# Two-phase raw Bass graph-attention layer with residual and layer norm: packed bf16/fp16 weights, masks and words shared by ACT, DVE and Pool

A Trainium2 kernel in raw Bass, reviewed for correctness before it was run.

## The reference

~~~python
import numpy as np
import jax
import jax.numpy as jnp
def _softmax(x, axis=-1):
    return jax.nn.softmax(x, axis=axis)
def _gelu(x):
    return jax.nn.gelu(x, approximate=True)
def _silu(x):
    return jax.nn.silu(x)
def _sigmoid(x):
    return jax.nn.sigmoid(x)
def _layernorm(x, axis=-1, eps=1e-5):
    m = jnp.mean(x, axis=axis, keepdims=True)
    v = jnp.var(x, axis=axis, keepdims=True)
    return (x - m) / jnp.sqrt(v + eps)
def _scatter_add(tgt, idx, src, axis=0):
    return tgt.at[idx].add(src)
def _segment_sum(src, seg, n):
    return jax.ops.segment_sum(src, seg, n)
kernel_name = 'mk_adj_resnorm_d1_adj_512_245d84'
def setup_inputs(seed: int = 0):
    np.random.seed(seed)
    _w = jnp.asarray
    def _rec_inputs():
        import jax
        import jax.numpy as jnp
        _gk = jax.random.key(seed)
        x = -0.0005963 + 1.001 * jax.random.normal(jax.random.fold_in(_gk, 1), (6144, 512), jnp.float32)
        _a = jax.random.bernoulli(jax.random.fold_in(_gk, 2), 0.00130208, (6144, 6144))
        _a = jnp.logical_or(_a, jnp.swapaxes(_a, -1, -2))
        _a = jnp.logical_or(_a, jnp.eye(6144, dtype=bool))
        adj = _a.astype(jnp.int32)
        return x, adj
    x, adj = _rec_inputs()
    def _L0_gnn_setup():
        import jax, jax.numpy as jnp
        import numpy as np
        N = 6144
        IN_F = 512
        H = 8
        DH = 64
        ALPHA = 0.2
        NEG = -1000000000.0
        key = jax.random.key(seed)
        k1, k2, k3, k4, k5 = jax.random.split(key, 5)
        x = jax.random.normal(k1, (N, IN_F), dtype=jnp.float32)
        adj = jax.random.randint(k2, (N, N), 0, 2, dtype=jnp.int32)
        W = jax.random.normal(k3, (H * DH, IN_F), dtype=jnp.float32) * (2.0 / (IN_F + H * DH)) ** 0.5
        b = jnp.zeros((H * DH,), dtype=jnp.float32)
        aw = jax.random.normal(k4, (H, DH, 2), dtype=jnp.float32) * (2.0 / (DH + 2)) ** 0.5
        return {'x': x, 'adj': adj, 'W': W, 'b': b, 'aw': aw}
    _L0_gnn_all = _L0_gnn_setup()
    _L0_gnn_in = {k: v for k, v in _L0_gnn_all.items() if k in ('W', 'b', 'aw', )}
    del _L0_gnn_all
    return {
        "x": x,
        "adj": adj,
        "L0_gnn_W": _L0_gnn_in["W"],
        "L0_gnn_b": _L0_gnn_in["b"],
        "L0_gnn_aw": _L0_gnn_in["aw"],
    }
def reference(x, adj, L0_gnn_W, L0_gnn_b, L0_gnn_aw):
    import jax
    import jax.numpy as jnp
    def _L0_gnn_ref(x, adj, W, b, aw):
        import jax, jax.numpy as jnp
        import numpy as np
        N = 6144
        IN_F = 512
        H = 8
        DH = 64
        ALPHA = 0.2
        NEG = -1000000000.0
        h = (x @ W.T + b).reshape(N, H, DH).transpose(1, 0, 2)
        a = jnp.einsum('hnd,hdk->hnk', h, aw)
        scores = jax.nn.leaky_relu(a[:, :, 0][:, :, None] + a[:, :, 1][:, None, :], ALPHA)
        mask = (adj > 0)[None, :, :]
        scores = jnp.where(mask, scores, NEG)
        p = jax.nn.softmax(scores, axis=2)
        p = jnp.where(mask, p, 0.0)
        out = jnp.einsum('hij,hjd->hid', p, h)
        out = out.transpose(1, 0, 2).reshape(N, H * DH)
        return out
    x = _layernorm(x + _L0_gnn_ref(x, adj, L0_gnn_W, L0_gnn_b, L0_gnn_aw), axis=-1)
    return x
_drawn_inputs = setup_inputs
def setup_inputs(seed=0):
    import zlib
    import numpy as np
    out = dict(_drawn_inputs(seed))
    spreads = {'L0_gnn_b': (0.0, 0.1)}
    factors = {}
    for name, (base, spread) in spreads.items():
        noise = np.random.default_rng([zlib.crc32(name.encode()), seed]).standard_normal(out[name].shape)
        drawn = base * np.exp(spread * noise) if base else spread * noise
        out[name] = jnp.asarray(drawn.astype(out[name].dtype))
    for name, factor in factors.items():
        out[name] = (out[name] * factor).astype(out[name].dtype)
    return out
~~~

## The kernel

A first version; none has passed the check yet.

The kernel computes an eight-head graph attention over 6144 nodes, adds the residual and normalises each row. Phase one projects x, builds `s`, `r` and `g` so that the softmax weight becomes `g_j * max(r_j, s_i)`, packs `s` and `r` each as a bf16 lead and an fp16 rest in one 32-bit word, and stores values as fp16 pairs. Phase two runs 48 frames (6 chunks of 1024 rows by 8 heads): DVE, or ACT with Pool, builds masked words in eight slots and PE accumulates both halves in PSUM. Scaling, residual, norm and next-chunk masks are interleaved with the following frames.

~~~python
from contextlib import ExitStack
import concourse.bass as bass
from concourse import mybir
N, F_IN, HEADS, DH = 6144, 512, 8, 64
F_OUT = HEADS * DH
P = 128
TILES = N // P
KB = F_IN // P
CHUNK = 1024
CHUNKS = N // CHUNK
CT = CHUNK // P
COL = DH + 1
PAIR = 2 * COL
PER_BANK = 512 // PAIR
BANKS = -(-CT // PER_BANK)
GROUP = 8
GROUPS = TILES // GROUP
POOL_FIRST, POOL_REST = (7,), (3, 7)
DVE_FIRST = tuple(k for k in range(GROUP) if k not in POOL_FIRST)
DVE_REST = tuple(k for k in range(GROUP) if k not in POOL_REST)
POOL_FRAME = len(POOL_FIRST) + (GROUPS - 1) * len(POOL_REST)
DVE_FRAME = TILES - POOL_FRAME
MASKS_AT = ((0,), (1,), (2,), (3, 4), (5, 6), (7,))
HALF_STEP = 100.0
RAW = 2
ALPHA, EPS = 0.2, 1e-5
WORD_SCALE = 2.0 ** 22
PART_SCALE = 2.0 ** 14
LEAST_REST = 4 * 2.0 ** -24
TINY = 1e-30
def count(engine, n):
    return n if isinstance(n, int) else engine.snap(n)
def mask_at(masks, g, k):
    at_k, which = (POOL_REST, 1) if k in POOL_REST else (DVE_REST, 0)
    return at(masks[which], g * len(at_k) + at_k.index(k), slice(None))
def made_before(g, at_first, at_rest, k):
    if isinstance(g, int) and g == 0:
        return at_first.index(k)
    return (g - 1) * len(at_rest) + (len(at_first) + at_rest.index(k))
def at(tensor, *index):
    keys = tuple(bass.ds(i, 1) if not isinstance(i, slice) else i for i in index)
    names = "abcdef"[:len(index)]
    ap = tensor[(slice(None),) + keys]
    return ap.rearrange(f"p {' '.join(names)} -> p ({' '.join(names)})")
def mask_pair(sb, name):
    return (sb(f"mask_bytes_{name}", [P, GROUPS * len(DVE_REST), CHUNK], mybir.dt.uint8),
            sb(f"mask_bf16_{name}", [P, GROUPS * len(POOL_REST), CHUNK], mybir.dt.bfloat16))
def project_block(nc, ctx, t, keep):
    dt, ALU, ACT, AX = mybir.dt, mybir.AluOpType, mybir.ActivationFunctionType, mybir.AxisListType
    f32, f16 = dt.float32, dt.float16
    def sb(name, shape, d=f32):
        return ctx.enter_context(nc.sbuf_tensor(name, shape, d))
    def sem(name):
        return ctx.enter_context(nc.semaphore(name))
    w_t = sb("w_t", [P, KB, F_OUT])
    att_w = sb("att_w", [P, KB, 2 * HEADS])
    bias_col = sb("bias_col", [P, KB])
    bias_row = sb("bias_row", [P, F_OUT])
    w_a = sb("w_a", [P, KB, 2 * HEADS])
    bias_a = sb("bias_a", [1, 2 * HEADS])
    ones = sb("ones", [1, P])
    ident = sb("ident", [P, P])
    XS = 2
    x_t = sb("x_t", [P, XS, KB, P])
    h = sb("h", [P, TILES, F_OUT])
    score = sb("score", [P, TILES, 2 * HEADS])
    h_max = sb("h_max", [P, TILES])
    part_max = sb("part_max", [P, HEADS + 1])
    all_max = sb("all_max", [P, HEADS + 1])
    h_bound = sb("h_bound", [P, 1])
    h_scale = sb("h_scale", [P, 1])
    arg = sb("arg", [P, 2, TILES * HEADS])
    expo = sb("expo", [P, 2, TILES * HEADS])
    lead = sb("lead", [P, 2, TILES * HEADS])
    g = sb("g", [P, TILES, HEADS])
    g_hi = sb("g_hi", [P, TILES, HEADS], f16)
    g_lo = sb("g_lo", [P, TILES, HEADS], f16)
    s_word = sb("s_word", [P, TILES * HEADS])
    s_rows = sb("s_rows", [P, 3, P])
    y = sb("y", [P, 2, F_OUT])
    g_big = y[:, 0, 0:TILES * HEADS].rearrange("p (t h) -> p t h", t=TILES)
    OUT_T = 4
    parts = sb("parts", [P, 2, HEADS, OUT_T, PAIR], f16)
    w_n = (parts[:, :, :, :, :].rearrange("p a h t c -> p (a h t c)")[:, 0:2 * KB * F_IN].bitcast(f32)
           .rearrange("p (fb k) -> p fb k", fb=KB))
    ps_h = [ctx.enter_context(nc.psum_tensor(f"ps_h{k}", [P, F_OUT], f32)) for k in range(2)]
    ps_a = [ctx.enter_context(nc.psum_tensor(f"ps_a{k}", [P, 512], f32)) for k in range(2)]
    ps_w = ctx.enter_context(nc.psum_tensor("ps_w", [P, 512], f32))
    weights_loaded, x_loaded = sem("weights_loaded"), sem("x_loaded")
    consts_set, ident_set = sem("consts_set"), sem("ident_set")
    folded, fold_out = sem("folded"), sem("fold_out")
    projected, h_out, a_out, h_maxed = sem("projected"), sem("h_out"), sem("a_out"), sem("h_maxed")
    maxed, reduced, scale_set = sem("maxed"), sem("reduced"), sem("scale_set")
    args_set, exps_set, words_set = sem("args_set"), sem("exps_set"), sem("words_set")
    leads_set, g_set = sem("leads_set"), sem("g_set")
    rows_turned, rows_out, rows_stored = sem("rows_turned"), sem("rows_out"), sem("rows_stored")
    y_set, hi_set, lo_set = sem("y_set"), sem("hi_set"), sem("lo_set")
    g_placed, parts_stored = sem("g_placed"), sem("parts_stored")
    raw0_loaded, mask0_set, step_set = sem("raw0_loaded"), sem("mask0_set"), sem("step_set")
    x_tiles = t["x_t"].rearrange("(kb k) (t j) -> t k kb j", k=P, j=P)
    adj_tiles = t["adj_t"].rearrange("(t j) i -> t j i", j=P)
    LOADS = 5
    u_view = score[:, :, 0:HEADS]
    v_view = score[:, :, HEADS:2 * HEADS]
    with nc.Block() as block:
        @block.sync
        def _(sp):
            sp.dma_start(w_t[:, :, :], t["w_t"].rearrange("(kb k) f -> k kb f", k=P)).then_inc(weights_loaded, 16)
            sp.dma_start(w_n[:, :, :], t["w_n"].rearrange("(fb f) k -> f fb k", f=P)).then_inc(weights_loaded, 16)
            sp.dma_start(bias_col[:, :], t["b_col"]).then_inc(weights_loaded, 16)
            sp.dma_start(bias_row[:, :], t["b"].broadcast_to([P, F_OUT])).then_inc(weights_loaded, 16)
            sp.dma_start(att_w[:, :, :], t["att_w"].rearrange("(fb f) c -> f fb c", f=P)).then_inc(weights_loaded, 16)
            for k in range(XS):
                sp.dma_start(x_t[:, k, :, :], x_tiles[k]).then_inc(x_loaded, 16)
            with sp.Fori(1, TILES // XS) as n:
                for k in range(XS):
                    sp.wait_ge(projected, n * XS + (k + 1 - XS))
                    sp.dma_start(x_t[:, k, :, :], x_tiles[bass.ds(n * XS + k, 1)].rearrange("o k kb j -> (o k) kb j")
                                 ).then_inc(x_loaded, 16)
            sp.wait_ge(rows_out, 1)
            sp.dma_start(t["s_rows"].rearrange("(a r) j -> r a j", r=P), s_rows[:, :, :]).then_inc(rows_stored, 16)
            with sp.Fori(0, TILES // OUT_T // 2) as n:
                for k in range(2):
                    split, placed = count(sp, (n * 2 + k + 1) * OUT_T), count(sp, n * 4 + 2 * k + 2)
                    sp.wait_ge(x_loaded, 16)
                    sp.wait_ge(lo_set, split)
                    sp.wait_ge(hi_set, split)
                    sp.wait_ge(g_placed, placed)
                    sp.dma_start(
                        t["values"][:, :, bass.ds((n * 2 + k) * OUT_T, OUT_T), :].rearrange("h p t c -> p h (t c)"),
                        parts[:, k, :, :, :].rearrange("p h t c -> p h (t c)")).then_inc(parts_stored, 16)
            sp.wait_ge(rows_stored, 16)
            sp.wait_ge(parts_stored, 16 * TILES // OUT_T)
        @block.gpsimd
        def _(pool):
            nc.gpsimd.memset(keep["step"][:, :], -HALF_STEP).then_inc(step_set, 1)
            nc.gpsimd.memset(ones[:, :], 1.0).then_inc(consts_set, 1)
            nc.gpsimd.memset(ident[:, :], 0.0).then_inc(consts_set, 1)
            pool.wait_ge(consts_set, 2)
            nc.gpsimd.affine_select(out=ident[:, :], in_=ident[:, :], compare_op=ALU.not_equal, fill=1.0,
                                    base=0, pattern=[[-1, P]], channel_multiplier=1).then_inc(ident_set, 1)
            pool.wait_ge(maxed, 2)
            nc.gpsimd.partition_all_reduce(all_max[:, :], part_max[:, :], P, bass.bass_isa.ReduceOp.max
                                           ).then_inc(reduced, 1)
            pool.wait_ge(g_set, 3)
            def place(n, k):
                tiles = bass.ds((n * 2 + k) * OUT_T, OUT_T)
                for col, src in ((DH, g_hi), (COL + DH, g_lo)):
                    nc.gpsimd.tensor_copy(parts[:, k, :, :, col], src[:, tiles, :].rearrange("p t h -> p h t")
                                          ).then_inc(g_placed, 1)
            for k in range(2):
                place(0, k)
            with pool.Fori(1, TILES // OUT_T // 2) as n:
                for k in range(2):
                    pool.wait_ge(parts_stored, (n * 2 + k - 1) * 16)
                    place(n, k)
        @block.scalar
        def _(act):
            act.wait_ge(folded, 1)
            nc.scalar.activation(w_a[:, :, :], ps_w[:, 0:KB * 2 * HEADS].rearrange("p (a c) -> p a c", a=KB),
                                 ACT.Copy).then_inc(fold_out, 1)
            nc.scalar.activation(bias_a[:, :], ps_w[0:1, 256:256 + 2 * HEADS], ACT.Copy).then_inc(fold_out, 1)
            def load_raw(i, k):
                act.dma_start(keep["raw"][:, k, :], adj_tiles[bass.ds(i, 1), :, 0:CHUNK].rearrange("o j i -> (o j) i")
                              ).then_inc(raw0_loaded, 16)
            def make_masks(g, reload):
                for k in range(GROUP):
                    i = g * GROUP + k
                    act.wait_ge(raw0_loaded, i * 16 + 16)
                    nc.scalar.activation(mask_at(keep["mask"][0], g, k), keep["raw"][:, k % RAW, :], ACT.Sigmoid,
                                         bias=keep["step"][:, 0:1], scale=2 * HALF_STEP).then_inc(mask0_set, 1)
                    if reload or k + RAW < GROUP:
                        act.wait_ge(mask0_set, i + 1)
                        load_raw(i + RAW, k % RAW)
            act.wait_ge(step_set, 1)
            for k in range(RAW):
                load_raw(k, k)
            with act.Fori(0, GROUPS - 1) as n:
                make_masks(n, True)
            make_masks(GROUPS - 1, False)
            act.wait_ge(args_set, 2)
            nc.scalar.activation(expo[:, 0, :], arg[:, 0, :], ACT.Exp, scale=ALPHA - 1.0).then_inc(exps_set, 1)
            nc.scalar.activation(expo[:, 1, :].rearrange("p (h t) -> p h t", h=HEADS),
                                 arg[:, 1, :].rearrange("p (t h) -> p h t", h=HEADS), ACT.Exp,
                                 scale=1.0 - ALPHA).then_inc(exps_set, 1)
            nc.scalar.activation(g[:, :, :], arg[:, 1, :].rearrange("p (t h) -> p t h", h=HEADS), ACT.Exp,
                                 scale=ALPHA).then_inc(exps_set, 1)
            act.wait_ge(rows_turned, 1)
            nc.scalar.activation(s_rows[:, :, :], ps_w[:, 0:3 * P].rearrange("p (a j) -> p a j", a=3), ACT.Copy
                                 ).then_inc(rows_out, 1)
            def leading(n, k, kk):
                i = n * 2 * OUT_T + k * OUT_T + kk
                act.wait_ge(y_set, i + 1)
                nc.scalar.activation(parts[:, k, :, kk, 0:DH], y[:, kk % 2, :].rearrange("p (h d) -> p h d", h=HEADS),
                                     ACT.Copy).then_inc(hi_set, 1)
            for k in range(2):
                for kk in range(OUT_T):
                    leading(0, k, kk)
            with act.Fori(1, TILES // OUT_T // 2) as n:
                for k in range(2):
                    act.wait_ge(parts_stored, (n * 2 + k - 1) * 16)
                    for kk in range(OUT_T):
                        leading(n, k, kk)
        @block.vector
        def _(dve):
            def take(i, k):
                dve.wait_ge(projected, i + 1)
                nc.vector.tensor_tensor(at(h, i, slice(None)), ps_h[k][:, :], bias_row[:, :], ALU.add).then_inc(h_out, 1)
                nc.vector.tensor_copy(at(score, i, slice(None)), ps_a[k][:, 0:2 * HEADS]).then_inc(a_out, 1)
                dve.wait_ge(h_out, i + 1)
                nc.vector.tensor_reduce(h_max[:, bass.ds(i, 1)], at(h, i, slice(None)), AX.X, ALU.max,
                                        apply_absolute_value=True).then_inc(h_maxed, 1)
            dve.wait_ge(weights_loaded, 16 * LOADS)
            with dve.Fori(0, TILES // 2) as n:
                for k in range(2):
                    take(n * 2 + k, k)
            dve.wait_ge(a_out, TILES)
            dve.wait_ge(h_maxed, TILES)
            nc.vector.tensor_reduce(part_max[:, 0:HEADS], v_view.rearrange("p t h -> p h t"), AX.X, ALU.max
                                    ).then_inc(maxed, 1)
            nc.vector.tensor_reduce(part_max[:, HEADS:HEADS + 1], h_max[:, :], AX.X, ALU.max).then_inc(maxed, 1)
            dve.wait_ge(reduced, 1)
            v_max = all_max[:, 0:HEADS]
            nc.vector.tensor_tensor(lead[:, 0, :].rearrange("p (c h t) -> p c t h", c=CHUNKS, h=HEADS),
                                    u_view.rearrange("p (c t) h -> p c t h", c=CHUNKS),
                                    v_max.unsqueeze(1).unsqueeze(1).broadcast_to([P, CHUNKS, CT, HEADS]), ALU.add
                                    ).then_inc(scale_set, 1)
            nc.vector.tensor_tensor(arg[:, 1, :].rearrange("p (t h) -> p t h", h=HEADS), v_view,
                                    v_max.unsqueeze(1).broadcast_to([P, TILES, HEADS]), ALU.subtract).then_inc(args_set, 1)
            nc.vector.tensor_scalar(h_bound[:, :], all_max[:, HEADS:HEADS + 1], TINY, None, ALU.max).then_inc(scale_set, 1)
            dve.wait_ge(scale_set, 2)
            nc.vector.tensor_scalar(arg[:, 0, :], lead[:, 0, :], 0.0, None, ALU.max).then_inc(args_set, 1)
            nc.vector.reciprocal(keep["inv_bound"][:, :], h_bound[:, :]).then_inc(scale_set, 1)
            dve.wait_ge(scale_set, 3)
            nc.vector.tensor_scalar(h_scale[:, :], keep["inv_bound"][:, :], PART_SCALE, None, ALU.mult).then_inc(scale_set, 1)
            dve.wait_ge(exps_set, 3)
            words = (s_word, keep["r_word"])
            for a in range(2):
                nc.vector.tensor_scalar(arg[:, a, :], expo[:, a, :], WORD_SCALE, None, ALU.mult).then_inc(words_set, 1)
            nc.vector.tensor_scalar(g_big, g[:, :, :], PART_SCALE, None, ALU.mult).then_inc(g_set, 1)
            dve.wait_ge(words_set, 2)
            HALF = -65536
            for a in range(2):
                for out in (lead[:, a, :], words[a][:, :]):
                    nc.vector.tensor_scalar(out.bitcast(dt.int32), arg[:, a, :].bitcast(dt.int32), HALF, None,
                                            ALU.bitwise_and).then_inc(leads_set, 1)
            dve.wait_ge(g_set, 1)
            nc.vector.tensor_copy(g_hi[:, :, :], g_big).then_inc(g_set, 1)
            dve.wait_ge(leads_set, 4)
            for a in range(2):
                nc.vector.tensor_tensor(expo[:, a, :], arg[:, a, :], lead[:, a, :], ALU.subtract).then_inc(words_set, 1)
            dve.wait_ge(words_set, 4)
            for a in range(2):
                low = words[a][:, :].bitcast(f16).rearrange("p (n two) -> p n two", two=2)[:, :, 0]
                nc.vector.tensor_scalar(low, expo[:, a, :], LEAST_REST, None, ALU.max).then_inc(words_set, 1)
            dve.wait_ge(words_set, 6)
            nc.vector.tensor_scalar(keep["neg_r_word"][:, :], keep["r_word"][:, :], -1.0, None, ALU.mult
                                    ).then_inc(words_set, 1)
            dve.wait_ge(g_set, 2)
            nc.vector.tensor_tensor(g_lo[:, :, :], g_big, g_hi[:, :, :], ALU.subtract).then_inc(g_set, 1)
            dve.wait_ge(scale_set, 4)
            dve.wait_ge(g_set, 3)
            def value(i, k):
                nc.vector.scalar_tensor_tensor(
                    out=y[:, k % 2, :].rearrange("p (h d) -> p h d", h=HEADS),
                    in0=at(h, i, slice(None)).rearrange("p (h d) -> p h d", h=HEADS), scalar=h_scale[:, 0:1],
                    in1=at(g, i, slice(None)).unsqueeze(2).broadcast_to([P, HEADS, DH]),
                    op0=ALU.mult, op1=ALU.mult).then_inc(y_set, 1)
            def remainder(i, k, kk):
                dve.wait_ge(hi_set, i + 1)
                nc.vector.tensor_tensor(parts[:, k, :, kk, COL:COL + DH],
                                        y[:, kk % 2, :].rearrange("p (h d) -> p h d", h=HEADS),
                                        parts[:, k, :, kk, 0:DH], ALU.subtract).then_inc(lo_set, 1)
            def split(n, k):
                base = (n * 2 + k) * OUT_T
                for kk in range(OUT_T + 1):
                    if kk < OUT_T:
                        if kk >= 2:
                            dve.wait_ge(lo_set, base + kk - 1)
                        value(base + kk, kk)
                    if kk:
                        remainder(base + kk - 1, k, kk - 1)
                dve.wait_ge(lo_set, base + OUT_T)
            for k in range(2):
                split(0, k)
            with dve.Fori(1, TILES // OUT_T // 2) as n:
                for k in range(2):
                    split(n, k)
        @block.tensor
        def _(pe):
            pe.wait_ge(weights_loaded, 16 * LOADS)
            pe.wait_ge(consts_set, 2)
            for kb in range(KB):
                for fb in range(KB):
                    nc.tensor.matmul(ps_w[:, kb * 2 * HEADS:(kb + 1) * 2 * HEADS], w_n[:, fb, kb * P:(kb + 1) * P],
                                     att_w[:, fb, :], start=fb == 0, stop=fb == KB - 1)
            for fb in range(KB):
                last = nc.tensor.matmul(ps_w[0:1, 256:256 + 2 * HEADS], bias_col[:, fb:fb + 1], att_w[:, fb, :],
                                        start=fb == 0, stop=fb == KB - 1)
            last.then_inc(folded, 1)
            pe.wait_ge(fold_out, 2)
            def project(i, k, used):
                pe.wait_ge(x_loaded, i * 16 + 16)
                if used:
                    pe.wait_ge(h_out, i - 1)
                    pe.wait_ge(a_out, i - 1)
                for kb in range(KB):
                    nc.tensor.matmul(ps_h[k % 2][:, :], x_t[:, k, kb, :], w_t[:, kb, :], start=kb == 0, stop=kb == KB - 1)
                for kb in range(KB):
                    nc.tensor.matmul(ps_a[k % 2][:, 0:2 * HEADS], x_t[:, k, kb, :], w_a[:, kb, :], start=kb == 0, stop=False)
                nc.tensor.matmul(ps_a[k % 2][:, 0:2 * HEADS], ones[:, :], bias_a[:, :], start=False, stop=True
                                 ).then_inc(projected, 1)
            for k in range(XS):
                project(k, k, k >= 2)
            with pe.Fori(1, TILES // XS) as n:
                for k in range(XS):
                    project(n * XS + k, k, True)
            pe.wait_ge(words_set, 6)
            pe.wait_ge(ident_set, 1)
            for a in range(3):
                last = nc.tensor.transpose(ps_w[:, a * P:(a + 1) * P], s_word[:, a * P:(a + 1) * P], ident[:, :])
            last.then_inc(rows_turned, 1)
def attend_block(nc, ctx, t, keep):
    dt, ALU, ACT = mybir.dt, mybir.AluOpType, mybir.ActivationFunctionType
    f32, f16, bf16 = dt.float32, dt.float16, dt.bfloat16
    def sb(name, shape, d=f32):
        return ctx.enter_context(nc.sbuf_tensor(name, shape, d))
    def sem(name):
        return ctx.enter_context(nc.semaphore(name))
    mask = (keep["mask"][0], mask_pair(sb, "odd"))
    raw, step, r_word, neg_r_word = keep["raw"], keep["step"], keep["r_word"], keep["neg_r_word"]
    s_sb = sb("s_sb", [P, 2, CHUNK])
    word = sb("word", [P, GROUP, CHUNK])
    vals = sb("vals", [P, 2, TILES, PAIR], f16)
    sums = sb("sums", [P, CT, PAIR])
    num = sums[:, :, 0:COL]
    head_out = sums[:, :, 0:DH]
    den = sb("den", [P, CT])
    inv = sb("inv", [P, CT])
    res = sb("res", [P, CT, F_OUT])
    total = sb("total", [P, CT])
    neg_mean = sb("neg_mean", [P, CT])
    square = sb("square", [P, CT])
    std = sb("std", [P, CT])
    rstd = sb("rstd", [P, CT])
    shift = sb("shift", [P, CT])
    eps = sb("eps", [P, 1])
    s_ps = [ctx.enter_context(nc.psum_tensor(f"s_ps{k}", [P, CHUNK], f32)) for k in range(2)]
    junk = ctx.enter_context(nc.psum_tensor("junk", [P, F_OUT], f32))
    acc = [ctx.enter_context(nc.psum_tensor(f"acc{k}", [P, 512], f32)) for k in range(BANKS)]
    def halves(k):
        return (word[:, k, :].bitcast(bf16).rearrange("p (n two) -> p n two", two=2)[:, :, 1],
                word[:, k, :].bitcast(f16).rearrange("p (n two) -> p n two", two=2)[:, :, 0])
    slots_freed = sem("slots_freed")
    dve_words = sem("dve_words")
    excess_set = sem("excess_set")
    maxed = sem("maxed")
    pool_words = sem("pool_words")
    s_loaded = sem("s_loaded")
    s_placed = sem("s_placed")
    vals_loaded = sem("vals_loaded")
    raw_loaded = sem("raw_loaded")
    masks_made = sem("masks_made")
    sums_out = sem("sums_out")
    summed = sem("summed")
    dens_set = sem("dens_set")
    invs_set = sem("invs_set")
    heads_out = sem("heads_out")
    heads_added = sem("heads_added")
    res_loaded = sem("res_loaded")
    eps_set = sem("eps_set")
    totals_set, means_set = sem("totals_set"), sem("means_set")
    squares_set, stds_set = sem("squares_set"), sem("stds_set")
    rstds_set, shifts_set = sem("rstds_set"), sem("shifts_set")
    normed = sem("normed")
    stored = sem("stored")
    adj_tiles = t["adj_t"].rearrange("(t j) i -> t j i", j=P)
    s_frames = t["s_rows"].rearrange("(f t) j -> f (t j)", t=CT)
    x_chunks = t["x"].rearrange("(c t i) f -> c i t f", t=CT, i=P)
    out_chunks = t["out"].rearrange("(c t i) f -> c i t f", t=CT, i=P)
    frames = CHUNKS * HEADS
    def over_frames(engine, frame, first_head_done, chunk_done):
        def chunk(c, odd, first, last):
            frame(c, 0, c * HEADS, odd, 0, follows=not first, masks=False, last=False)
            first_head_done(c, not first)
            with engine.Fori(0, (HEADS - 2) // 2) as n:
                for k in range(2):
                    frame(c, n * 2 + (k + 1), c * HEADS + n * 2 + (k + 1), odd, 1 - k, follows=True,
                          masks=not last, last=False)
            frame(c, HEADS - 1, c * HEADS + HEADS - 1, odd, 1, follows=True, masks=False, last=last)
        chunk(0, 0, True, False)
        with engine.Fori(0, (CHUNKS - 2) // 2) as m:
            for k in range(2):
                chunk(m * 2 + (k + 1), 1 - k, False, False)
        chunk(CHUNKS - 1, 1, False, True)
        chunk_done()
    with nc.Block() as block:
        @block.sync
        def _(sp):
            def load_frame(f, head, slot):
                sp.dma_start(s_sb[:, slot, :], s_frames[bass.ds(f, 1), :].broadcast_to([P, CHUNK])).then_inc(s_loaded, 16)
                sp.dma_start(vals[:, slot, :, :], t["values"][bass.ds(head, 1)].rearrange("o p t c -> (o p) t c")
                             ).then_inc(vals_loaded, 16)
            def frame(c, h, f, odd, h_odd, follows, masks, last):
                if not last:
                    masked, placed, freed = (count(sp, n) for n in (f * POOL_FRAME + 1, f + 1, f * TILES + GROUP))
                    sp.wait_ge(s_loaded, 16)
                    sp.wait_ge(pool_words, masked)
                    sp.wait_ge(s_placed, placed)
                    sp.wait_ge(slots_freed, freed)
                    after = 0 if isinstance(h, int) and h == HEADS - 1 else h + 1
                    load_frame(f + 1, after, 1 - h_odd)
                for k in range(GROUP if masks else 0):
                    j = (h - 1) * GROUP + k
                    sp.wait_ge(masks_made, c * TILES + j + 1)
                    sp.dma_start(raw[:, k % RAW, :],
                                 adj_tiles[bass.ds(j, 1), :, bass.ds((c + 1) * CHUNK, CHUNK)]
                                 .rearrange("o j i -> (o j) i")).then_inc(raw_loaded, 16)
            def store(c):
                sp.wait_ge(normed, (c + 1) * CT)
                sp.dma_start(out_chunks[bass.ds(c, 1)].rearrange("o i t f -> (o i) t f"), res[:, :, :]).then_inc(stored, 16)
            def first_head_done(c, follows):
                if follows:
                    store(c - 1)
                    sp.wait_ge(stored, c * 16)
                sp.dma_start(res[:, :, :], x_chunks[bass.ds(c, 1)].rearrange("o i t f -> (o i) t f")).then_inc(res_loaded, 16)
            load_frame(0, 0, 0)
            over_frames(sp, frame, first_head_done, lambda: store(CHUNKS - 1))
            sp.wait_ge(stored, CHUNKS * 16)
        @block.scalar
        def _(act):
            act.sem_inc(s_placed, 1)
            act.sem_inc(masks_made, RAW)
            act.sem_inc(sums_out, BANKS)
            act.sem_inc(heads_out, 1)
            def place(f, slot):
                act.wait_ge(s_loaded, f * 16 + 16)
                nc.scalar.activation(s_ps[slot][:, :], s_sb[:, slot, :], ACT.Copy).then_inc(s_placed, 1)
            def make_mask(c, h, odd, k):
                act.wait_ge(raw_loaded, (c * TILES + (h - 1) * GROUP + k) * 16 + 16)
                nc.scalar.activation(mask_at(mask[1 - odd], h - 1, k), raw[:, k % RAW, :], ACT.Sigmoid,
                                     bias=step[:, 0:1], scale=2 * HALF_STEP).then_inc(masks_made, 1)
            def unmasked(f, h, h_odd, g, k):
                n = f * POOL_FRAME + made_before(g, POOL_FIRST, POOL_REST, k)
                at_r = bass.ds(h * TILES + g * GROUP + k, 1)
                act.wait_ge(slots_freed, f * TILES + g * GROUP + (k + 1))
                nc.scalar.activation(word[:, k, :], s_sb[:, h_odd, :], ACT.Relu, bias=neg_r_word[:, at_r]
                                     ).then_inc(excess_set, 1)
                act.wait_ge(excess_set, n + 1)
                nc.scalar.activation(word[:, k, :], word[:, k, :], ACT.Identity, bias=r_word[:, at_r]).then_inc(maxed, 1)
            def scale(f):
                act.wait_ge(invs_set, f + 1)
                act.wait_ge(summed, f + 1)
                for k in range(CT):
                    last = nc.scalar.activation(head_out[:, k, :], num[:, k, 0:DH], ACT.Copy, scale=inv[:, k:k + 1])
                last.then_inc(heads_out, 1)
            def norm_stats(c):
                act.wait_ge(heads_added, (c + 1) * HEADS + 1)
                for k in range(CT):
                    act.wait_ge(totals_set, c * CT + k) if not (isinstance(c, int) and c * CT + k == 0) else None
                    nc.scalar.activation(junk[:, :], res[:, k, :], ACT.Identity, accum_out=total[:, k:k + 1]
                                         ).then_inc(totals_set, 1)
                act.wait_ge(totals_set, c * CT + CT)
                nc.scalar.mul(neg_mean[:, :], total[:, :], -1.0 / F_OUT).then_inc(means_set, 1)
                act.wait_ge(means_set, c + 1)
                for k in range(CT):
                    act.wait_ge(squares_set, c * CT + k) if not (isinstance(c, int) and c * CT + k == 0) else None
                    nc.scalar.activation(junk[:, :], res[:, k, :], ACT.Square, bias=neg_mean[:, k:k + 1],
                                         accum_out=square[:, k:k + 1]).then_inc(squares_set, 1)
                act.wait_ge(squares_set, c * CT + CT)
                nc.scalar.activation(std[:, :], square[:, :], ACT.Sqrt, bias=eps[:, 0:1], scale=1.0 / F_OUT
                                     ).then_inc(stds_set, 1)
            def norm_out(c):
                act.wait_ge(rstds_set, c + 1)
                act.wait_ge(shifts_set, c + 1)
                for k in range(CT):
                    nc.scalar.activation(res[:, k, :], res[:, k, :], ACT.Identity, bias=shift[:, k:k + 1],
                                         scale=rstd[:, k:k + 1]).then_inc(normed, 1)
            def frame(c, h, f, odd, h_odd, follows, masks, last):
                first_head = isinstance(h, int) and h == 0
                act.wait_ge(s_loaded, f * 16 + 16)
                for g in range(GROUPS):
                    for k in (POOL_REST if g else POOL_FIRST):
                        unmasked(f, h, h_odd, g, k)
                    if g == 0 and not last:
                        act.wait_ge(dve_words, f * DVE_FRAME + 1)
                        place(f + 1, 1 - h_odd)
                    if g == 0 and masks:
                        act.wait_ge(pool_words, f * POOL_FRAME + 1)
                    if g == 1 and follows:
                        scale(f - 1)
                    if g == 3 and first_head and follows:
                        norm_stats(c - 1)
                    for k in MASKS_AT[g] if masks else ():
                        make_mask(c, h, odd, k)
                act.wait_ge(slots_freed, (f + 1) * TILES + GROUP)
                act.wait_ge(heads_added, f + 1)
                for b in range(BANKS):
                    n = min(PER_BANK, CT - b * PER_BANK)
                    nc.scalar.activation(sums[:, b * PER_BANK:b * PER_BANK + n, :],
                                         acc[b][:, 0:n * PAIR].rearrange("p (t c) -> p t c", t=n), ACT.Copy
                                         ).then_inc(sums_out, 1)
            def first_head_done(c, follows):
                if follows:
                    norm_out(c - 1)
            def chunk_done():
                scale(frames - 1)
                norm_stats(CHUNKS - 1)
                norm_out(CHUNKS - 1)
            act.wait_ge(eps_set, 1)
            place(0, 0)
            over_frames(act, frame, first_head_done, chunk_done)
        @block.vector
        def _(dve):
            dve.sem_inc(dve_words, 1)
            def words(f, h, odd, h_odd, g, ks):
                for k in ks:
                    dve.wait_ge(slots_freed, f * TILES + g * GROUP + (k + 1))
                    nc.vector.scalar_tensor_tensor(
                        out=word[:, k, :], in0=s_ps[h_odd][:, :],
                        scalar=r_word[:, bass.ds(h * TILES + g * GROUP + k, 1)],
                        in1=mask_at(mask[odd], g, k), op0=ALU.max, op1=ALU.mult).then_inc(dve_words, 1)
            def invert(f):
                dve.wait_ge(dens_set, f + 1)
                dve.wait_ge(heads_out, f + 1)
                nc.vector.reciprocal(inv[:, :], den[:, :]).then_inc(invs_set, 1)
            def invert_std(c):
                dve.wait_ge(stds_set, c + 1)
                nc.vector.reciprocal(rstd[:, :], std[:, :]).then_inc(rstds_set, 1)
            def frame(c, h, f, odd, h_odd, follows, masks, last):
                first_head = isinstance(h, int) and h == 0
                if first_head:
                    dve.wait_ge(masks_made, c * TILES + RAW)
                dve.wait_ge(s_placed, f + 2)
                words(f, h, odd, h_odd, 0, DVE_FIRST)
                words(f, h, odd, h_odd, 1, DVE_REST)
                if follows:
                    invert(f - 1)
                with dve.Fori(2, GROUPS - 1) as g:
                    words(f, h, odd, h_odd, g, DVE_REST)
                words(f, h, odd, h_odd, GROUPS - 1, DVE_REST[:4])
                if first_head and follows:
                    invert_std(c - 1)
                words(f, h, odd, h_odd, GROUPS - 1, DVE_REST[4:])
            def chunk_done():
                invert(frames - 1)
                invert_std(CHUNKS - 1)
            over_frames(dve, frame, lambda c, follows: None, chunk_done)
        @block.gpsimd
        def _(pool):
            pool.sem_inc(pool_words, 1)
            pool.sem_inc(heads_added, 1)
            nc.gpsimd.memset(eps[:, :], EPS).then_inc(eps_set, 1)
            def words(f, odd, g):
                for k in (POOL_FIRST if isinstance(g, int) and g == 0 else POOL_REST):
                    n = f * POOL_FRAME + made_before(g, POOL_FIRST, POOL_REST, k)
                    pool.wait_ge(maxed, n + 1)
                    nc.gpsimd.tensor_tensor(word[:, k, :], word[:, k, :], mask_at(mask[odd], g, k), ALU.mult).then_inc(pool_words, 1)
            def add_parts(f):
                pool.wait_ge(sums_out, (f + 2) * BANKS)
                nc.gpsimd.tensor_tensor(num, sums[:, :, 0:COL], sums[:, :, COL:PAIR], ALU.add).then_inc(summed, 1)
                pool.wait_ge(eps_set, 1)
                pool.wait_ge(summed, f + 1)
                nc.gpsimd.tensor_scalar(den[:, :], num[:, :, DH], TINY, keep["inv_bound"][:, 0:1], ALU.max, ALU.mult
                                        ).then_inc(dens_set, 1)
            def add_head(f, c, h):
                pool.wait_ge(heads_out, f + 2)
                pool.wait_ge(res_loaded, c * 16 + 16)
                cols = res[:, :, bass.ds(h * DH, DH)]
                nc.gpsimd.tensor_tensor(cols, cols, head_out[:, :, :], ALU.add).then_inc(heads_added, 1)
            def shifts(c):
                pool.wait_ge(rstds_set, c + 1)
                pool.wait_ge(means_set, c + 1)
                nc.gpsimd.tensor_tensor(shift[:, :], neg_mean[:, :], rstd[:, :], ALU.mult).then_inc(shifts_set, 1)
            def frame(c, h, f, odd, h_odd, follows, masks, last):
                first_head = isinstance(h, int) and h == 0
                if follows:
                    add_parts(f - 1)
                if first_head:
                    pool.wait_ge(masks_made, c * TILES + RAW)
                words(f, odd, 0)
                words(f, odd, 1)
                if follows:
                    if first_head:
                        add_head(f - 1, c - 1, HEADS - 1)
                    else:
                        add_head(f - 1, c, h - 1)
                with pool.Fori(2, GROUPS) as g:
                    words(f, odd, g)
            def first_head_done(c, follows):
                if follows:
                    shifts(c - 1)
            def chunk_done():
                add_parts(frames - 1)
                add_head(frames - 1, CHUNKS - 1, HEADS - 1)
                shifts(CHUNKS - 1)
            over_frames(pool, frame, first_head_done, chunk_done)
        @block.tensor
        def _(pe):
            pe.sem_inc(slots_freed, GROUP)
            def tile(f, h_odd, g, k, made_by, n, first):
                pe.wait_ge(made_by, n)
                hi, lo = halves(k)
                v = at(vals, h_odd, g * GROUP + k, slice(None))
                for i in range(CT):
                    b, a = i // PER_BANK, i % PER_BANK
                    if first and a == 0:
                        pe.wait_ge(sums_out, f * BANKS + (b + 1))
                    out = acc[b][:, a * PAIR:(a + 1) * PAIR]
                    nc.tensor.matmul(out, hi[:, i * P:(i + 1) * P], v, start=first and a == 0, stop=False,
                                     skip_group_check=True)
                    last = nc.tensor.matmul(out, lo[:, i * P:(i + 1) * P], v, start=False, stop=True, skip_group_check=True)
                last.then_inc(slots_freed, 1)
            def head(f, h_odd):
                pe.wait_ge(vals_loaded, f * 16 + 16)
                def group(g, at_pool):
                    for k in range(GROUP):
                        first = isinstance(g, int) and g == 0 and k == 0
                        if k in at_pool:
                            n = f * POOL_FRAME + made_before(g, POOL_FIRST, POOL_REST, k)
                            tile(f, h_odd, g, k, pool_words, n + 2, first)
                        else:
                            n = f * DVE_FRAME + made_before(g, DVE_FIRST, DVE_REST, k)
                            tile(f, h_odd, g, k, dve_words, n + 2, first)
                group(0, POOL_FIRST)
                with pe.Fori(1, GROUPS) as g:
                    group(g, POOL_REST)
            with pe.Fori(0, frames // 2) as n:
                for k in range(2):
                    head(n * 2 + k, k)
def build(nc, t):
    dt = mybir.dt
    t["s_rows"] = nc.dram_tensor("s_rows_dram", (CHUNKS * HEADS * CT, P), dt.float32, kind="Internal").ap()
    t["values"] = nc.dram_tensor("values_dram", (HEADS, P, TILES, PAIR), dt.float16, kind="Internal").ap()
    with ExitStack() as ctx:
        def sb(name, shape, d):
            return ctx.enter_context(nc.sbuf_tensor(name, shape, d))
        keep = {
            "mask": (mask_pair(sb, "even"),),
            "raw": sb("raw", [P, RAW, CHUNK], dt.int32),
            "step": sb("step", [P, 1], dt.float32),
            "r_word": sb("r_word", [P, HEADS * TILES], dt.float32),
            "neg_r_word": sb("neg_r_word", [P, HEADS * TILES], dt.float32),
            "inv_bound": sb("inv_bound", [P, 1], dt.float32),
        }
        with ExitStack() as first:
            project_block(nc, first, t, keep)
        with ExitStack() as second:
            attend_block(nc, second, t, keep)
def kernel(x, adj, L0_gnn_W, L0_gnn_b, L0_gnn_aw):
    import numpy as np
    import concourse.bacc as bacc
    from concourse.bass_utils import run_bass_kernel_spmd
    x, adj, w, b, aw = (np.asarray(a) for a in (x, adj, L0_gnn_W, L0_gnn_b, L0_gnn_aw))
    att_w = np.zeros((HEADS, DH, 2, HEADS), aw.dtype)
    for head in range(HEADS):
        att_w[head, :, :, head] = aw[head]
    att_w = att_w.reshape(F_OUT, 2 * HEADS)
    arrays = {
        "x": x, "x_t": np.ascontiguousarray(x.T), "adj_t": np.ascontiguousarray(adj.T),
        "w_n": w, "w_t": np.ascontiguousarray(w.T), "b": b.reshape(1, -1), "b_col": b.reshape(KB, P).T, "att_w": att_w,
    }
    nc = bacc.Bacc("TRN2", target_bir_lowering=False, num_devices=1, dynamic_dma_scratch_size=2048)
    t = {n: nc.dram_tensor(f"{n}_dram", a.shape, mybir.dt.from_np(a.dtype), kind="ExternalInput").ap()
         for n, a in arrays.items()}
    t["out"] = nc.dram_tensor("out_dram", (N, F_OUT), mybir.dt.float32, kind="ExternalOutput").ap()
    build(nc, t)
    r = run_bass_kernel_spmd(nc, [{f"{n}_dram": np.ascontiguousarray(a) for n, a in arrays.items()}], core_ids=[0])
    return r.results[0]["out_dram"]
~~~

## The check

The check is the build for the chip, then a run in the instruction-level simulator with its race detector on. The run must end, and the outputs must be finite and agree with the reference within bounds. The ways it can end:

A. it passes
B. a data race: two accesses to the same memory (SBUF, PSUM or DRAM) that nothing orders, a PSUM bank conflict among them
C. a semaphore race: a wait that different increments can meet, or an increment or clear that is not ordered with a wait and can change what the wait sees
D. deadlock or hang: instructions wait on each other for ever, whether the build finds the cycle, the simulator stops, or the run times out
E. NaN or inf turns up in an output or on the way
F. wrong values: finite, but they differ from the reference by more than the check allows
G. a read of memory that was never written or still holds another tile's data, or an access out of bounds
H. the build refuses the kernel: no space, an operand or instruction that the hardware rules do not allow, or a check of the builder such as low-precision accumulation
I. the chip stops the program with an error

## The review, before the run

**SBUF space.** Phase one is the tight one. `mask_pair` "even" takes 61,440 B, `raw` 8,192, `h` 98,304 and `parts` 16,640. With the rest the sum is 226,408 B per partition. 224 KiB less `dynamic_dma_scratch_size=2048` is 227,328 B, so about 900 B remain for padding and constants. Phase two needs 220,876 B. Both fit, the first narrowly.

**PSUM.** Phase one uses 5 banks. Phase two uses 4 (`s_ps`) + 1 (`junk`) + 3 (`acc`) = 8. Three groups of 130 columns share a bank. Only `start=first and a == 0` clears the bits, so groups 1 and 2 overwrite on their first write, as the Trainium skill's PSUM page describes. PE waits `sums_out >= f*BANKS + (b+1)` before reusing each bank. ACT fills `s_ps[1-h_odd]` only after `dve_words >= f*DVE_FRAME + 1`.

**Word slots.** Tile T = 48f+8g+k needs `slots_freed >= T+1`. With the initial 8, that is exactly the release of T−8. DVE makes 7+5·6 = 37 words a frame and Pool 1+5·2 = 11. PE waits for n+2 because both counters start at 1. The order of `DVE_REST` and `POOL_REST` matches `made_before`.

**Frame loads.** `load_frame(f+1)` waits for Pool words, placements and matmuls of frame f−1. That covers every reader of `s_sb[1-h_odd]` and `vals[1-h_odd]`.

**Masks.** Heads 1 to 6 make 48 masks for chunk c+1 in the other pair, after all words of frame f−1. The DMA of raw tile j waits `masks_made >= c*TILES + j + 1`, which with the initial 2 means mask j−2 is finished. Readers wait for `c*TILES + RAW`.

**Head tail.** The chain is `sums_out` → `summed`/`dens_set` → `invs_set` → `heads_out` → `heads_added`, then ACT overwrites `sums` at `heads_added >= f+1`. Counts agree for f = 0 and f = 47.

**Norm and possible cycles.** In a chunk's first frame Pool adds the last head after its group 1. ACT takes the statistics in group 3, DVE inverts in group 5, and Pool shifts after its words. Nothing earlier waits on a later step. The store waits for `normed`, and the reload of `res` waits for `stored`. `junk` rewrites are ordered by `totals_set` and `squares_set`.

**Phase one aliases.** `w_n` lies in `parts`, whose first write follows `g_set >= 3`, long after the fold. `g_big` lies in `y[:,0]`, rewritten only after `g_lo`. `ps_w` is reused after `fold_out`. All 130 columns of `parts` are written (ACT 0–63, Pool 64 and 129, DVE 65–128). The 12 stores match the final wait of 192.

**Numerics.** `s`, `r` ≤ 1, so words stay ≤ 2^22 and the rest stays inside fp16. ACT's `(s-r)+r` may move a word by one ulp. `LEAST_REST`, four fp16 steps, keeps that from borrowing into the lead half. Masks from sigmoid(±100) become exactly 0 and 1. `inv = 1/den`, with `inv_bound` already multiplied into `den`, cancels the scales. The variance is the biased one, as in the reference.

**Build.** Matmuls mix a bf16 stationary operand with fp16 moving data. Several `rearrange` calls merge a size-one axis whose stride is not contiguous (`"o k kb j -> (o k) kb j"`). Semaphore name `maxed` occurs in both phases. All look acceptable, but no line proves it.

**Least trusted.** DMA semaphores with two transfers in flight: `x_loaded`, `raw0_loaded`, `raw_loaded`, `parts_stored`, and possibly `vals_loaded`. `pe.wait_ge(x_loaded, i * 16 + 16)` can run while tile i+1 is also loading. The skill's DMA page says that on silicon such a wait can be met by mixed increments. Each of these semaphores is fed by one issuing queue, and every other semaphore has one producing engine, so a checker that keeps queue order would accept it. A second doubt is the reuse of SBUF and PSUM between the two blocks, which rests on the block-end barrier.

Every count and buffer traced closes; the remaining doubt is about checker and builder rules.

A 0.61, B 0.07, C 0.10, D 0.04, E 0.02, F 0.04, G 0.02, H 0.09, I 0.01
Forecast: A.

## The result

The version failed with a semaphore race.

~~~text
SemaphoreRace: PE (I-781) waits for semaphore $101 x_loaded >= 16, which can be met by SP (I-57) (incremented it to 16) and also by SP (I-58) (incremented it to 32): on hardware the wait may pass after either.
~~~

## The repair

A later version passed the same check. Against the failing version:

~~~diff
--- before.py
+++ after.py
@@ -28,8 +28,8 @@
 PART_SCALE = 2.0 ** 14
 LEAST_REST = 4 * 2.0 ** -24
 TINY = 1e-30
-def count(engine, n):
-    return n if isinstance(n, int) else engine.snap(n)
+def slot_count(i, slot, slots):
+    return (i - slot) * (16 // slots) + 16
 def mask_at(masks, g, k):
     at_k, which = (POOL_REST, 1) if k in POOL_REST else (DVE_REST, 0)
     return at(masks[which], g * len(at_k) + at_k.index(k), slice(None))
@@ -86,17 +86,19 @@
     ps_h = [ctx.enter_context(nc.psum_tensor(f"ps_h{k}", [P, F_OUT], f32)) for k in range(2)]
     ps_a = [ctx.enter_context(nc.psum_tensor(f"ps_a{k}", [P, 512], f32)) for k in range(2)]
     ps_w = ctx.enter_context(nc.psum_tensor("ps_w", [P, 512], f32))
-    weights_loaded, x_loaded = sem("weights_loaded"), sem("x_loaded")
+    weights_loaded, x_loaded = sem("weights_loaded"), [sem(f"x_loaded{k}") for k in range(XS)]
     consts_set, ident_set = sem("consts_set"), sem("ident_set")
     folded, fold_out = sem("folded"), sem("fold_out")
     projected, h_out, a_out, h_maxed = sem("projected"), sem("h_out"), sem("a_out"), sem("h_maxed")
     maxed, reduced, scale_set = sem("maxed"), sem("reduced"), sem("scale_set")
     args_set, exps_set, words_set = sem("args_set"), sem("exps_set"), sem("words_set")
+    sp_waited = sem("sp_waited")
     leads_set, g_set = sem("leads_set"), sem("g_set")
     rows_turned, rows_out, rows_stored = sem("rows_turned"), sem("rows_out"), sem("rows_stored")
     y_set, hi_set, lo_set = sem("y_set"), sem("hi_set"), sem("lo_set")
-    g_placed, parts_stored = sem("g_placed"), sem("parts_stored")
-    raw0_loaded, mask0_set, step_set = sem("raw0_loaded"), sem("mask0_set"), sem("step_set")
+    g_placed, parts_stored = sem("g_placed"), [sem(f"parts_stored{k}") for k in range(2)]
+    raw0_loaded = [sem(f"raw0_loaded{k}") for k in range(RAW)]
+    mask0_set, step_set = sem("mask0_set"), sem("step_set")
     x_tiles = t["x_t"].rearrange("(kb k) (t j) -> t k kb j", k=P, j=P)
     adj_tiles = t["adj_t"].rearrange("(t j) i -> t j i", j=P)
     LOADS = 5
@@ -111,26 +113,28 @@
             sp.dma_start(bias_row[:, :], t["b"].broadcast_to([P, F_OUT])).then_inc(weights_loaded, 16)
             sp.dma_start(att_w[:, :, :], t["att_w"].rearrange("(fb f) c -> f fb c", f=P)).then_inc(weights_loaded, 16)
             for k in range(XS):
-                sp.dma_start(x_t[:, k, :, :], x_tiles[k]).then_inc(x_loaded, 16)
+                sp.dma_start(x_t[:, k, :, :], x_tiles[k]).then_inc(x_loaded[k], 16)
             with sp.Fori(1, TILES // XS) as n:
                 for k in range(XS):
                     sp.wait_ge(projected, n * XS + (k + 1 - XS))
                     sp.dma_start(x_t[:, k, :, :], x_tiles[bass.ds(n * XS + k, 1)].rearrange("o k kb j -> (o k) kb j")
-                                 ).then_inc(x_loaded, 16)
+                                 ).then_inc(x_loaded[k], 16)
             sp.wait_ge(rows_out, 1)
             sp.dma_start(t["s_rows"].rearrange("(a r) j -> r a j", r=P), s_rows[:, :, :]).then_inc(rows_stored, 16)
             with sp.Fori(0, TILES // OUT_T // 2) as n:
                 for k in range(2):
-                    split, placed = count(sp, (n * 2 + k + 1) * OUT_T), count(sp, n * 4 + 2 * k + 2)
-                    sp.wait_ge(x_loaded, 16)
-                    sp.wait_ge(lo_set, split)
-                    sp.wait_ge(hi_set, split)
-                    sp.wait_ge(g_placed, placed)
+                    sp.wait_ge(lo_set, (n * 2 + k + 1) * OUT_T)
+                    sp.sem_inc(sp_waited, 1)
+                    sp.wait_ge(hi_set, (n * 2 + k + 1) * OUT_T)
+                    sp.sem_inc(sp_waited, 1)
+                    sp.wait_ge(g_placed, n * 4 + 2 * k + 2)
+                    sp.sem_inc(sp_waited, 1)
                     sp.dma_start(
                         t["values"][:, :, bass.ds((n * 2 + k) * OUT_T, OUT_T), :].rearrange("h p t c -> p h (t c)"),
-                        parts[:, k, :, :, :].rearrange("p h t c -> p h (t c)")).then_inc(parts_stored, 16)
+                        parts[:, k, :, :, :].rearrange("p h t c -> p h (t c)")).then_inc(parts_stored[k], 16)
             sp.wait_ge(rows_stored, 16)
-            sp.wait_ge(parts_stored, 16 * TILES // OUT_T)
+            for k in range(2):
+                sp.wait_ge(parts_stored[k], 16 * TILES // OUT_T // 2)
         @block.gpsimd
         def _(pool):
             nc.gpsimd.memset(keep["step"][:, :], -HALF_STEP).then_inc(step_set, 1)
@@ -152,7 +156,7 @@
                 place(0, k)
             with pool.Fori(1, TILES // OUT_T // 2) as n:
                 for k in range(2):
-                    pool.wait_ge(parts_stored, (n * 2 + k - 1) * 16)
+                    pool.wait_ge(parts_stored[k], n * 16)
                     place(n, k)
         @block.scalar
         def _(act):
@@ -162,11 +166,11 @@
             nc.scalar.activation(bias_a[:, :], ps_w[0:1, 256:256 + 2 * HEADS], ACT.Copy).then_inc(fold_out, 1)
             def load_raw(i, k):
                 act.dma_start(keep["raw"][:, k, :], adj_tiles[bass.ds(i, 1), :, 0:CHUNK].rearrange("o j i -> (o j) i")
-                              ).then_inc(raw0_loaded, 16)
+                              ).then_inc(raw0_loaded[k], 16)
             def make_masks(g, reload):
                 for k in range(GROUP):
                     i = g * GROUP + k
-                    act.wait_ge(raw0_loaded, i * 16 + 16)
+                    act.wait_ge(raw0_loaded[k % RAW], slot_count(i, k % RAW, RAW))
                     nc.scalar.activation(mask_at(keep["mask"][0], g, k), keep["raw"][:, k % RAW, :], ACT.Sigmoid,
                                          bias=keep["step"][:, 0:1], scale=2 * HALF_STEP).then_inc(mask0_set, 1)
                     if reload or k + RAW < GROUP:
@@ -198,7 +202,7 @@
                     leading(0, k, kk)
             with act.Fori(1, TILES // OUT_T // 2) as n:
                 for k in range(2):
-                    act.wait_ge(parts_stored, (n * 2 + k - 1) * 16)
+                    act.wait_ge(parts_stored[k], n * 16)
                     for kk in range(OUT_T):
                         leading(n, k, kk)
         @block.vector
@@ -300,7 +304,7 @@
             last.then_inc(folded, 1)
             pe.wait_ge(fold_out, 2)
             def project(i, k, used):
-                pe.wait_ge(x_loaded, i * 16 + 16)
+                pe.wait_ge(x_loaded[k], slot_count(i, k, XS))
                 if used:
                     pe.wait_ge(h_out, i - 1)
                     pe.wait_ge(a_out, i - 1)
@@ -356,10 +360,10 @@
     excess_set = sem("excess_set")
     maxed = sem("maxed")
     pool_words = sem("pool_words")
-    s_loaded = sem("s_loaded")
+    s_loaded = [sem(f"s_loaded{k}") for k in range(2)]
     s_placed = sem("s_placed")
-    vals_loaded = sem("vals_loaded")
-    raw_loaded = sem("raw_loaded")
+    vals_loaded = [sem(f"vals_loaded{k}") for k in range(2)]
+    raw_loaded = [sem(f"raw_loaded{k}") for k in range(RAW)]
     masks_made = sem("masks_made")
     sums_out = sem("sums_out")
     summed = sem("summed")
@@ -369,6 +373,7 @@
     heads_added = sem("heads_added")
     res_loaded = sem("res_loaded")
     eps_set = sem("eps_set")
+    sp_waited, pool_waited = sem("sp_waited2"), sem("pool_waited")
     totals_set, means_set = sem("totals_set"), sem("means_set")
     squares_set, stds_set = sem("squares_set"), sem("stds_set")
     rstds_set, shifts_set = sem("rstds_set"), sem("shifts_set")
@@ -398,16 +403,17 @@
         @block.sync
         def _(sp):
             def load_frame(f, head, slot):
-                sp.dma_start(s_sb[:, slot, :], s_frames[bass.ds(f, 1), :].broadcast_to([P, CHUNK])).then_inc(s_loaded, 16)
+                sp.dma_start(s_sb[:, slot, :], s_frames[bass.ds(f, 1), :].broadcast_to([P, CHUNK])).then_inc(s_loaded[slot], 16)
                 sp.dma_start(vals[:, slot, :, :], t["values"][bass.ds(head, 1)].rearrange("o p t c -> (o p) t c")
-                             ).then_inc(vals_loaded, 16)
+                             ).then_inc(vals_loaded[slot], 16)
             def frame(c, h, f, odd, h_odd, follows, masks, last):
                 if not last:
-                    masked, placed, freed = (count(sp, n) for n in (f * POOL_FRAME + 1, f + 1, f * TILES + GROUP))
-                    sp.wait_ge(s_loaded, 16)
-                    sp.wait_ge(pool_words, masked)
-                    sp.wait_ge(s_placed, placed)
-                    sp.wait_ge(slots_freed, freed)
+                    sp.wait_ge(pool_words, f * POOL_FRAME + 1)
+                    sp.sem_inc(sp_waited, 1)
+                    sp.wait_ge(s_placed, f + 1)
+                    sp.sem_inc(sp_waited, 1)
+                    sp.wait_ge(slots_freed, f * TILES + GROUP)
+                    sp.sem_inc(sp_waited, 1)
                     after = 0 if isinstance(h, int) and h == HEADS - 1 else h + 1
                     load_frame(f + 1, after, 1 - h_odd)
                 for k in range(GROUP if masks else 0):
@@ -415,7 +421,7 @@
                     sp.wait_ge(masks_made, c * TILES + j + 1)
                     sp.dma_start(raw[:, k % RAW, :],
                                  adj_tiles[bass.ds(j, 1), :, bass.ds((c + 1) * CHUNK, CHUNK)]
-                                 .rearrange("o j i -> (o j) i")).then_inc(raw_loaded, 16)
+                                 .rearrange("o j i -> (o j) i")).then_inc(raw_loaded[k % RAW], 16)
             def store(c):
                 sp.wait_ge(normed, (c + 1) * CT)
                 sp.dma_start(out_chunks[bass.ds(c, 1)].rearrange("o i t f -> (o i) t f"), res[:, :, :]).then_inc(stored, 16)
@@ -434,10 +440,10 @@
             act.sem_inc(sums_out, BANKS)
             act.sem_inc(heads_out, 1)
             def place(f, slot):
-                act.wait_ge(s_loaded, f * 16 + 16)
+                act.wait_ge(s_loaded[slot], slot_count(f, slot, 2))
                 nc.scalar.activation(s_ps[slot][:, :], s_sb[:, slot, :], ACT.Copy).then_inc(s_placed, 1)
             def make_mask(c, h, odd, k):
-                act.wait_ge(raw_loaded, (c * TILES + (h - 1) * GROUP + k) * 16 + 16)
+                act.wait_ge(raw_loaded[k % RAW], slot_count(c * TILES + (h - 1) * GROUP + k, k % RAW, RAW))
                 nc.scalar.activation(mask_at(mask[1 - odd], h - 1, k), raw[:, k % RAW, :], ACT.Sigmoid,
                                      bias=step[:, 0:1], scale=2 * HALF_STEP).then_inc(masks_made, 1)
             def unmasked(f, h, h_odd, g, k):
@@ -478,7 +484,7 @@
                                          scale=rstd[:, k:k + 1]).then_inc(normed, 1)
             def frame(c, h, f, odd, h_odd, follows, masks, last):
                 first_head = isinstance(h, int) and h == 0
-                act.wait_ge(s_loaded, f * 16 + 16)
+                act.wait_ge(s_loaded[h_odd], slot_count(f, h_odd, 2))
                 for g in range(GROUPS):
                     for k in (POOL_REST if g else POOL_FIRST):
                         unmasked(f, h, h_odd, g, k)
@@ -559,8 +565,8 @@
             def add_parts(f):
                 pool.wait_ge(sums_out, (f + 2) * BANKS)
                 nc.gpsimd.tensor_tensor(num, sums[:, :, 0:COL], sums[:, :, COL:PAIR], ALU.add).then_inc(summed, 1)
-                pool.wait_ge(eps_set, 1)
                 pool.wait_ge(summed, f + 1)
+                pool.sem_inc(pool_waited, 1)
                 nc.gpsimd.tensor_scalar(den[:, :], num[:, :, DH], TINY, keep["inv_bound"][:, 0:1], ALU.max, ALU.mult
                                         ).then_inc(dens_set, 1)
             def add_head(f, c, h):
@@ -612,7 +618,7 @@
                     last = nc.tensor.matmul(out, lo[:, i * P:(i + 1) * P], v, start=False, stop=True, skip_group_check=True)
                 last.then_inc(slots_freed, 1)
             def head(f, h_odd):
-                pe.wait_ge(vals_loaded, f * 16 + 16)
+                pe.wait_ge(vals_loaded[h_odd], slot_count(f, h_odd, 2))
                 def group(g, at_pool):
                     for k in range(GROUP):
                         first = isinstance(g, int) and g == 0 and k == 0
~~~

## Why

**The fault.** `x_loaded` is one semaphore for two buffers that load at the same time. SP fills both slots of `x_t` with nothing between the transfers:

`for k in range(XS):` / `sp.dma_start(x_t[:, k, :, :], x_tiles[k]).then_inc(x_loaded, 16)`

With `XS = 2` the count can go to 16 and then 32. PE, in `project`, executes `pe.wait_ge(x_loaded, i * 16 + 16)`. Only i = 0 asks for 16, so the reported wait is the first projection. I-57 and I-58, which raise the count to 16 and to 32, are then the two loads before the loop.

PE has earlier waits on `weights_loaded`, `consts_set` and `fold_out`. None of them orders the load of tile 1 after PE's wait for tile 0. The wait means "tile 0 has landed", but its count can also be met with increments from tile 1. The tool says this: the wait "can be met by" either.

The loop keeps the pattern. For tile i = 2n+k, SP waits `projected >= i - 1`, which says that tile i−2 has been projected. Tile i−1 may still be in flight when load i starts.

`weights_loaded` shows the safe contrast. Five loads share it, but both readers wait for `16 * LOADS`, a total that needs all five.

**What removes it.** `x_loaded` becomes a list with one semaphore per slot. PE waits `x_loaded[k]` for `slot_count(i, k, XS)`, which is `(i - k) * 8 + 16`: 16, 32, 48 for successive tiles of that slot. The next load into slot k is issued only after the previous tile of that slot is projected, so after PE's wait for it. At each wait only one increment can reach the count. This is a cure: the count now identifies the transfer.

**The same fault elsewhere.** The report names only `x_loaded`. By reading, four more semaphores had the same shape; the repair splits each by slot, and `s_loaded` with them:

- `raw0_loaded`: raw tile i+2 is issued after mask i, while tile i+1 may be in flight.
- `raw_loaded`: `masks_made` starts at `RAW`, so load j waits only for mask j−2.
- `parts_stored`: ACT and Pool want block q−2 stored, while the store of q−1 may be running.
- `vals_loaded`: load f+1 waits for work of frame f−1, not for `vals` load f to land. The `s_sb` loads do not overlap: the constant wait `sp.wait_ge(s_loaded, 16)` holds load 1 until load 0 has landed, and later the `pool_words` wait for frame f−1 needs ACT steps that follow the `place` of frame f, which waited for load f. Neither does anything for `vals_loaded`.

In each of the loads, the existing buffer-reuse wait also puts the next increment of that slot after the earlier wait; for `parts_stored`, SP's waits on `hi_set` and `g_placed` do. For example, `slots_freed >= f * TILES + GROUP` shows that PE has finished frame f−1.

**What has nothing to do with it.** The `sp_waited` and `pool_waited` increments order nothing, since no printed line waits on them. Replacing `count`, with its `snap`, by plain expressions does not change a count. Dropping `pool.wait_ge(eps_set, 1)` changes no protection: ACT, which reads `eps`, has its own wait. The constant waits on `x_loaded` and `s_loaded` could not stay as written once those names became lists.

**Not settled.** Splitting `x_loaded` alone should remove the printed message (not run). That the checker would next have reported the other four is likely from the shape, but not run; whether it would have reported `s_loaded` is not known. Why the extra increments were placed between SP's waits is not shown.

## On a chip

Yes, it can do harm: the Trainium skill, page "DMA: Bandwidth & Descriptors", says that up to 16 DMA engines add to the count as each finishes, so a later transfer's early completions can fill an earlier one's count, and stale partitions were observed on trn2 that way. Here PE could multiply an `x_t` slot that has only partly landed and give wrong projections with no error. For the very first tile the earlier waits on weights and the fold make it less likely, but no line excludes it; this kernel was not run on a chip.

## The review in hindsight

The review found the cause and forecast another outcome. It listed `x_loaded`, `raw0_loaded`, `raw_loaded`, `parts_stored` and possibly `vals_loaded` as least trusted, and noted that `pe.wait_ge(x_loaded, i * 16 + 16)` can run while tile i+1 is also loading.

The step that went wrong is: "Each of these semaphores is fed by one issuing queue, and every other semaphore has one producing engine, so a checker that keeps queue order would accept it." That the checker credits queue order was assumed with no support. The skill page the review itself cited says completion is not FIFO per issuing engine, so one queue does not make the increments ordered.

The code was enough to decide. Two `dma_start` calls each add 16 with no wait between them, and the consumer waits for 16 of a possible 32. The review put this at 0.10 and closed with "Every count and buffer traced closes". Matching totals, such as 12 stores against 192, show that a wait can be met, not which transfer meets it. Leaving `s_loaded` off its list was right as far as overlapping transfers go: by reading, its loads do not overlap.

## What to carry to other kernels

For every DMA semaphore, ask whether a second transfer that increments it can be issued before the wait on the first has passed. If it can, and nothing holds it until the first has landed, a wait for a partial count does not name a transfer, even when one queue issues both. Give each buffer slot its own semaphore, and check that the slot's reuse wait places the next increment after the earlier wait; where loads share a semaphore and nothing holds a later one until the earlier has landed, check that the reader waits for the total of everything that can be issued on it before that wait passes. When one double-buffered load fails this test, apply it to every other double-buffered load and store in the kernel.
